# A change to a kernel

A Trainium2 kernel in raw Bass. Each change is traced through the code before it is run; then its result is given, and at the end why.

## The inputs

The reference program's inputs, by name, type and shape:

~~~text
x: float32 [2, 1024, 256]
ctx_1024: float32 [2, 77, 256]
fside_1x16xSxS2_0: float32 [1, 16, 1024, 77]
mask_BxS2_bk0: bool [2, 77]
g_xattn: float32 [4]
g_ffn: float32 [4]
L0_xattn_Wq: float32 [256, 256]
L0_xattn_bq: float32 [256]
L0_xattn_Wk: float32 [256, 256]
L0_xattn_bk: float32 [256]
L0_xattn_Wv: float32 [256, 256]
L0_xattn_bv: float32 [256]
L0_xattn_Wp: float32 [256, 256]
L0_xattn_bp: float32 [256]
L0_ffn_W_fc: float32 [1024, 256]
L0_ffn_b_fc: float32 [1024]
L0_ffn_A_fc: float32 [16, 256]
L0_ffn_B_fc: float32 [1024, 16]
L0_ffn_W_proj: float32 [256, 1024]
L0_ffn_b_proj: float32 [256]
L0_ffn_A_proj: float32 [16, 1024]
L0_ffn_B_proj: float32 [256, 16]
L1_xattn_W_a: float32 [256, 256]
L1_xattn_W_p: float32 [100, 256]
L1_xattn_V_p: float32 [1, 100]
L1_ffn_ln_g: float32 [256]
L1_ffn_ln_b: float32 [256]
L1_ffn_w_qkv_l: float32 [256, 1536]
L1_ffn_w_out_l: float32 [512, 256]
L1_ffn_null_q: float32 [256]
L1_ffn_rt_q: float32 [1, 256]
L1_ffn_rt_kv: float32 [1, 256]
L1_ffn_rms_g: float32 [256]
L1_ffn_w_q_h: float32 [256, 512]
L1_ffn_w_kv_h: float32 [256, 8, 128]
L1_ffn_null_kv: float32 [2, 8, 64]
L1_ffn_w_out_h: float32 [512, 256]
L2_xattn_w_sim: float32 [768]
L2_xattn_b_sim: float32 [1]
L2_xattn_W_qv: float32 [1024, 256]
L2_xattn_b_qv: float32 [256]
L2_ffn_wf: float32 [256, 256]
L2_ffn_uf: float32 [256, 256]
L2_ffn_bf: float32 [256]
L2_ffn_wi: float32 [256, 256]
L2_ffn_ui: float32 [256, 256]
L2_ffn_bi: float32 [256]
L2_ffn_wc: float32 [256, 256]
L2_ffn_uc: float32 [256, 256]
L2_ffn_bc: float32 [256]
L2_ffn_wo: float32 [256, 256]
L2_ffn_uo: float32 [256, 256]
L2_ffn_bo: float32 [256]
L2_ffn_in_c: float32 [256]
L3_xattn_q_w: float32 [256, 256]
L3_xattn_q_b: float32 [256]
L3_xattn_k_w: float32 [256, 256]
L3_xattn_k_b: float32 [256]
L3_xattn_v_w: float32 [256, 256]
L3_xattn_v_b: float32 [256]
L3_xattn_o_w: float32 [256, 256]
L3_xattn_o_b: float32 [256]
L3_ffn_gate_w: float32 [16, 256]
L3_ffn_w1: float32 [16, 256, 128]
L3_ffn_w3: float32 [16, 256, 128]
L3_ffn_w2: float32 [16, 128, 256]
~~~

## The kernel

This version passes the check below. Parts that the changes do not touch are left out, as marked.

~~~python
from contextlib import ExitStack
import numpy as np
import concourse.bass as bass
from concourse import mybir
F32 = mybir.dt.float32
BF16 = mybir.dt.bfloat16
U8 = mybir.dt.uint8
I32 = mybir.dt.int32
ALU = mybir.AluOpType
ACT = mybir.ActivationFunctionType
AX = mybir.AxisListType
P = 128
B, S, D = 2, 1024, 256
NT = B * S // P
# ... lines 15 to 32 left out
NE, TOP, INTER = 16, 4, 128
# ... lines 34 to 36 left out
PACKS = {
# ... lines 38 to 47 left out
    "H": [("gate", DC * NE)],
# ... lines 49 to 51 left out
LOADS = {"A": 32, "B": 32 + 16 * 16, "C": 64, "D": 32, "E": 32, "F": 32, "G": 32, "H": 96}
# ... lines 53 to 60 left out
        self.eng, self.sem, self.base, self.k, self.i, self.per = eng, sem, 0, 0, None, 0
# ... lines 62 to 85 left out
TOTALS = {
    "xn_ready": {"A": 16, "B": 16, "C": 16, "D": 16, "E": 16, "F": 16, "G": 16, "H": 16},
    "xT_ps": {"A": 8, "B": 8, "C": 8, "D": 16, "E": 8, "F": 8, "G": 8, "H": 8},
    "xT_ready": {"A": 8, "B": 8, "C": 8, "D": 16, "E": 8, "F": 8, "G": 8, "H": 8},
    "x_new": {"A": 16, "B": 16, "C": 16, "D": 16, "E": 16, "F": 16, "G": 16, "H": 16},
    "y_ps": {"A": 16, "B": 16, "C": 16, "D": 16, "E": 16, "F": 8, "G": 16, "H": 16},
    "var": {"A0": 1, "A1": 1, "B0": 1, "B1": 1, "C": 1, "D": 2, "E": 1, "F": 1, "G": 1, "H": 1},
    "std": {"A0": 1, "A1": 1, "B0": 1, "B1": 1, "C": 1, "D": 2, "E": 1, "F": 1, "G": 1, "H": 1},
# ... lines 94 to 111 left out
def done(layer, name):
    total = 0
    for each, count in TOTALS[name].items():
        if each == layer:
            return total
        total += count
def build(nc, ins, out):
    ctx = ExitStack()
    with ctx:
# ... lines 121 to 123 left out
        def sem(name):
            if name not in sems:
                sems[name] = ctx.enter_context(nc.semaphore(name))
            return sems[name]
# ... lines 128 to 148 left out
        for name in ("G", "H"):
# ... lines 150 to 167 left out
        def carve(specs, base=work, at=0):
            views = {}
            for name, dims in specs:
# ... lines 171 to 176 left out
                elif len(dims) == 3:
                    v = v.rearrange("p (a b c) -> p a b c", a=dims[0], b=dims[1])
                elif len(dims) == 4:
# ... lines 180 to 183 left out
        NJ = B * S * TOP // P + NE
# ... lines 185 to 200 left out
        A = carve([("xn", (B, D)), ("xnT", (DC, B * P)), ("qT", (2, DC, B * P)), ("sub", (2, HPC * SC)),
                   ("p", (2, HPC * (SC + 1))), ("pT", (2, NCHUNK * P)), ("oT", (B, DC * P)), ("gb", (D,)),
                   ("mx", (2, HPC)), ("sum", (2, HPC)), ("rs", (2, HPC)), ("em", (NU, HPC)), ("nm", (NT, 1))])
# ... lines 204 to 225 left out
        def mask_bias_sp(sp):
# ... lines 227 to 229 left out
            sp.wait_ge(sem("x_new"), NT + done("A", "x_new"))
# ... lines 231 to 251 left out
        def heads16_pe(pe, L):
# ... lines 253 to 295 left out
            def queries(n, co):
# ... lines 297 to 300 left out
                if updated > 0:
                    pe.wait_ge(s("x_new"), updated + done(L, "x_new"))
# ... lines 303 to 355 left out
            def project(g):
# ... lines 357 to 359 left out
                if g:
                    pe.wait_ge(s("x_new"), g + done(L, "x_new"))
# ... lines 362 to 378 left out
            for g in range(NG16 + 2):
# ... lines 380 to 411 left out
                if L == "G" and g == NG16:
                    pe.wait_ge(sem("H_in"), LOADS["H"])
# ... lines 414 to 571 left out
        def heads16_dve(dve, L):
# ... lines 573 to 623 left out
            def weigh_sum(k):
                dve.wait_ge(s("p_ready"), k + 1 + done(L, "p_ready"))
                link(ve.tensor_reduce(A["sum"][:, k % 2, :], weights_of(L, k), AX.X, ALU.add))
                ve.reciprocal(A["rs"][:, k % 2, :], A["sum"][:, k % 2, :]).then_inc(s("rs_ready"), 1)
            def update(g):
                n, b = divmod(g, B)
                dve.wait_ge(s("y_ps"), g + 1 + done(L, "y_ps"))
                finish(n + b * HT, Y_REG, None, {"A": 0, "G": 3}[L], None, s("x_new"))
# ... lines 632 to 642 left out
            for g in range(NG16 + 2):
# ... lines 644 to 651 left out
                if L == "A" and g == NG16:
                    dve.wait_ge(s("x_new"), B * B_EARLY.stop + done(L, "x_new"))
# ... lines 654 to 721 left out
        def ffn_quant_pool(pool, q):
# ... lines 723 to 732 left out
            elif step == 1:
                link(gp.tensor_scalar(d, d, high, low, ALU.min, ALU.max))
            elif step == 2:
# ... lines 736 to 772 left out
        def ffn_lora_proj(pe):
            lo = pk["lora"]
            pe.wait_ge(sem("x_new"), NT + done("A", "x_new"))
# ... lines 776 to 780 left out
        def ffn_pe(pe):
# ... lines 782 to 790 left out
            def pair(n, more, first=False):
# ... lines 792 to 803 left out
                for b in range(B):
                    pe.wait_ge(sem("x_new"), nth(n, B, b) - B + done("B", "x_new"))
# ... lines 806 to 833 left out
        def ffn_dve(dve):
            def pair(n, more):
# ... lines 836 to 838 left out
                for b in range(B):
                    dve.wait_ge(sem("y_ps"), nth(n, B, b) + done("B", "y_ps"))
                    finish(n + b * HT, ps[:, 5 + b, 0:D], rw["B"]["bproj"], 4, BW["tmp"][:, b, :], sem("x_new"))
# ... lines 842 to 857 left out
        def local_pe(pe):
# ... lines 859 to 902 left out
            def weigh(g, r):
                pe.wait_ge(sem("aT_ready"), 2 * g + r + 1 + done("C", "aT_ready"))
                if g and r:
                    pe.wait_ge(sem("x_new"), 6 + done("C", "x_new"))
# ... lines 907 to 968 left out
        def local_dve(dve):
# ... lines 970 to 1012 left out
            def update(g, r, k):
# ... lines 1014 to 1019 left out
                if g == 0:
                    link(add)
                    ve.bn_stats(stats[:, t, :], x[:, t, :]).then_inc(sem("x_new"), 1)
                else:
                    add.then_inc(sem("x_new"), 1)
# ... lines 1025 to 1045 left out
        EW = carve([("xn", (2, B, D)), ("hqT", (2, DC * B * P)), ("ehT", (2, DC * B * P)), ("aT", (3, B * P)), ("RT", (DC, B * SC)),
                    ("srow", (B * SC,)), ("sim", (HT, B, SC)), ("mx", (HT, B)), ("sum", (HT, B)), ("wgt", (B, HT)), ("wr", (B, HT)),
# ... lines 1048 to 1052 left out
        def sim_pe(pe):
# ... lines 1054 to 1099 left out
            def from_weighed(i, b):
                y = ps[:, 4 + i % 2 * 2 + b, 0:D]
                if i >= 2:
                    pe.wait_ge(sem("x_new"), nth(i - 2, B, b) + done("E", "x_new"))
# ... lines 1104 to 1203 left out
        def sim_dve(dve):
# ... lines 1205 to 1232 left out
            def sums(h):
                dve.wait_ge(sem("E_exp"), h + 1)
                link(ve.tensor_reduce(half(EW["sum"], h), half(EW["sim"], h), AX.X, ALU.add))
                link(ve.reciprocal(half(EW["sum"], h), half(EW["sum"], h)))
            def weights(h):
                ve.tensor_tensor(half(EW["sim"], h), half(EW["sim"], h), per_tile(half(EW["sum"], h)),
# ... lines 1239 to 1243 left out
            def update(i):
                for b in range(B):
                    dve.wait_ge(sem("y_ps"), nth(i, B, b) + done("E", "y_ps"))
                    finish(i + b * HT, ps[:, 4 + i % 2 * 2 + b, 0:D], rw["E"]["bqv"], 2, EW["tmp"][:, b, :], sem("x_new"))
# ... lines 1248 to 1408 left out
        def rnn_dve(dve):
# ... lines 1410 to 1451 left out
            def update(s):
                for j in range(FJ):
                    dve.wait_ge(sem("F_h_ready"), s * FJ + j + 1)
                    for b in range(B):
                        finish(s * FJ + j + b * HT, GW["y"][:, j, b, :], None, 6, None, sem("x_new"))
# ... lines 1457 to 1471 left out
        NR = NG * HT
        PAD = HT // 2
        RT = carve([("s", (NG, HT)), ("u", (NG, HT)), ("sc", (NG, HT)), ("pos", (NG, HT)), ("one", (NG, HT)), ("sel", (NG, HT)),
# ... lines 1475 to 1477 left out
                    ("flow", (P,)), ("group", (NR,)), ("turned", (NR,)), ("which", (NG,)), ("col", (6,)),
# ... lines 1479 to 1488 left out
        LW = carve([("qT", (HC, S)), ("p", (2, 4, 2 * P)), ("pT", (2, 8 * P)), ("oT", (HC, P)), ("nm", (2, 4)), ("sum", (2, 4)),
# ... lines 1490 to 1519 left out
        HWK = carve([("qT", (HC, NQ)), ("selT", (2, S)), ("p", (2, 2, NKV)), ("pT", (2, 2 * NKV)), ("oT", (HC, P)), ("routed", (2, D)),
                     ("gnull", (D,)), ("A", (2, P)), ("nsn", (2, H8)), ("top", (2, 2)), ("nm", (2, 2)), ("dn", (2, 2)), ("sum", (2, 2)),
# ... lines 1522 to 1535 left out
        def light_dve(dve, update_local):
# ... lines 1537 to 1555 left out
            group, turned, which = RT["group"][0:NR], RT["turned"][0:NR], RT["which"][0:NR]
# ... lines 1557 to 1590 left out
            def route_setup():
# ... lines 1592 to 1596 left out
                half = group.rearrange("p (g t) -> p g t", g=NG)
# ... lines 1598 to 1605 left out
                link(ve.tensor_scalar(flow[:, 0:NR], group, 0.0, NEG, ALU.is_equal, ALU.mult))
# ... lines 1607 to 1617 left out
            def rounds(first, count):
                for k in range(first, first + count):
# ... lines 1620 to 1626 left out
                    share = ve.scalar_tensor_tensor(out=flow[:, 0:NR], in0=turned, scalar=1.0, in1=group, op0=ALU.mult, op1=ALU.mult,
# ... lines 1628 to 1651 left out
            def search(r):
# ... lines 1653 to 1657 left out
                link(ve.scalar_tensor_tensor(out=RT["group"], in0=turned_, scalar=RT["need"], in1=RT["above"], op0=ALU.is_ge, op1=ALU.mult,
# ... lines 1659 to 1718 left out
            def choose(i, slot):
# ... lines 1720 to 1722 left out
                elif step == SEARCHES - 1:
                    search_end()
                elif step == SEARCHES:
                    mark()
                elif step == SEARCHES + 1:
                    token_pairs()
                elif step == SEARCHES + 2:
                    places()
                    onehots(0, 0, 2)
                elif step == SEARCHES + 3:
                    onehots(0, 2, 5)
                elif step == SEARCHES + 4:
                    onehots(0, 5, HT)
                elif step < 2 * HT - 1:
# ... lines 1737 to 1751 left out
            def weigh_sum(n, u):
                dve.wait_ge(sem("p_ready"), nth(n, 2, u) + done("D", "p_ready"))
                ve.reciprocal(LW["rs"][:, u, :], LW["sum"][:, u, :]).then_inc(sem("rs_ready"), 1)
# ... lines 1755 to 1766 left out
            def between(b, i, slot):
                if b:
                    choose(i, slot)
                elif i % 2 == 0:
# ... lines 1771 to 1797 left out
            for b in range(B):
                if b == 0:
# ... lines 1800 to 1809 left out
                    dve.wait_ge(sem("x_new"), NT + done("C", "x_new"))
# ... lines 1811 to 1847 left out
        def light_act(act):
# ... lines 1849 to 1880 left out
            def exps(n, u):
                act.wait_ge(sem("D_nm_ready"), nth(n, 2, u))
                for h in range(4):
                    a = nc.scalar.activation(LW["p"][:, u, h, :], ps[:, 1 + 2 * u + h % 2, h // 2 * D:(h // 2 + 1) * D],
                                             ACT.Exp, bias=LW["nm"][:, u, h % 2 * 2 + h // 2:h % 2 * 2 + h // 2 + 1],
                                             accum_out=LW["sum"][:, u, h:h + 1])
# ... lines 1887 to 1957 left out
        def light_pe(pe):
# ... lines 1959 to 1969 left out
            def project_qk(b, g):
# ... lines 1971 to 1974 left out
                if b == 0 and QK_BANK[g % len(QK_BANK)] in (3, 7) and g < len(QK_BANK):
                    pe.wait_ge(sem("x_new"), (HT + 4 if g == 2 else NT) + done("C", "x_new"))
# ... lines 1977 to 2143 left out
        def heavy_dve(dve):
# ... lines 2145 to 2168 left out
            def weigh_sum(b, u):
# ... lines 2170 to 2173 left out
                sum_, pn, rs = (HWK[k][:, u % 2, :] for k in ("sum", "pn", "rs"))
# ... lines 2175 to 2183 left out
            def scatter(b):
                for t in range(HT):
# ... lines 2186 to 2189 left out
                    ve.bn_stats(stats[:, n, :], x[:, n, :]).then_inc(sem("x_new"), 1)
# ... lines 2191 to 2199 left out
            for b in range(B):
# ... lines 2201 to 2206 left out
                for u in range(NHU):
# ... lines 2208 to 2213 left out
                    elif u % 2 == 0:
# ... lines 2215 to 2220 left out
        def heavy_act(act):
# ... lines 2222 to 2240 left out
            def exps(b, u):
                n = b * NHU + u
                act.wait_ge(sem("D_nmh"), n + 1)
                for j in range(2):
                    nc.scalar.activation(HWK["p"][:, u % 2, j, :], ps[:, u % 2 * 2 + j, :], ACT.Exp,
                                         bias=HWK["nm"][:, u % 2, j:j + 1], accum_out=HWK["sum"][:, u % 2, j:j + 1])
# ... lines 2247 to 2274 left out
        def heavy_pe(pe):
# ... lines 2276 to 2299 left out
            def project_q(b):
                pe.wait_ge(sem("D_slots"), 4 * B)
                for c in range(HC):
                    if b and c % 2 == 0:
                        pe.wait_ge(sem("x_new"), c // 2 + 5 + done("D", "x_new"))
# ... lines 2305 to 2309 left out
            def project_v(b, k):
                if k >= 2:
                    pe.wait_ge(sem("D_kh"), nth(b, HC, KH_BANK.index(VH_BANK[k])))
                elif b:
                    pe.wait_ge(sem("x_new"), VH_BANK[k] + 1 + done("D", "x_new"))
# ... lines 2315 to 2367 left out
            def scatter(b, first, last):
                if first == 0:
                    pe.wait_ge(sem("D_routed"), (b + 1) * QC)
                    pe.wait_ge(sem("D_selT"), (b + 1) * 2 * QC)
                for t in range(first, last):
                    if t >= 4:
                        pe.wait_ge(sem("x_new"), b * HT + t - 3 + done("D", "x_new"))
                    for j in range(QC):
                        mm = nc.tensor.matmul(ps[:, 4 + t % 4, 0:D], HWK["selT"][:, j, t * P:(t + 1) * P], HWK["routed"][:, j, :],
                                              start=j == 0, stop=j == QC - 1)
                    mm.then_inc(sem("D_scat_ps"), 1)
            pe.wait_ge(sem("D_x_light"), NT)
            turn_keys(0)
            project_k(0, 0)
            turn_queries(0)
            for b in range(B):
                for c in range(1, HC):
                    project_k(b, c)
                if b:
                    scatter(0, 0, 4)
                project_v(b, 2)
                project_v(b, 3)
                if b:
                    scatter(0, 4, HT)
                project_q(b)
                project_v(b, 0)
                project_v(b, 1)
                null_scores(b)
                scores(b, 0)
                pe.wait_ge(sem("D_vh"), nth(b, KC, KC - 1))
                scores(b, 1)
                for u in range(NHU):
                    if u == 0:
                        pe.wait_ge(sem("D_sn"), b + 1)
                    turn_p(b, u)
                    if u == HC + 1:
                        project_out(b, 0)
                    if u + 2 < NHU:
                        scores(b, u + 2)
                    if b == 0 and u == NHU - 2:
                        turn_keys(1)
                    if b == 0 and u == NHU - 1:
                        turn_queries(1)
                    if u:
                        weigh_v(b, u - 1)
                weigh_v(b, NHU - 1)
                if b == 0:
                    project_k(1, 0)
                project_out(b, 1)
            scatter(B - 1, 0, HT)
        EW2 = DC * 2 * INTER
        EWID = EW2 + D
        MB = big[:, :].rearrange("p (e n) -> p e n", e=NE)
        TPAD, NHOT = HT, 4
        MW = carve([("pr", (NT, NE)), ("gt", (NT, NE)), ("eq", (NT, NE)), ("cum", (NT, NE)), ("mcs", (NT, NE)), ("nm", (NT,)),
                    ("slot", (NT, NE)),
                    ("top", (NT, 8)), ("u8", (NT, 8)), ("c16", (4, NT)), ("hi", (NT, TOP)), ("hi16", (NT * TOP // 2,)), ("lo16", (NT * TOP // 2,)), ("gate", (TOP, NT)),
                    ("id", (NT,)), ("pcol", (1,)), ("ce", (2 * NE,)), ("end", (2 * NE,)), ("off", (2 * NE,)), ("jump", (NE,)),
                    ("xT", (2, DC * P)), ("sg", (2, INTER)), ("act", (2, INTER)), ("actT", (2, P)), ("y", (3, 2, D)),
                    ("hot_lo", (NHOT, TOP * P // 2)), ("hot_hi", (NHOT, TOP * NJ // 2)),
                    ("hot_at", (NHOT, TOP * NJ // 2)), ("ej", (1,))])
        F16 = mybir.dt.float16
        HOT_LO = MW["hot_lo"].bitcast(F16).rearrange("p j (n k) -> p j n k", k=TOP)
        HOT_AT = MW["hot_at"].bitcast(F16).rearrange("p j (n k) -> p j n k", k=TOP)
        HOT_HI = MW["hot_hi"].bitcast(F16).rearrange("p j (n k) -> p j n k", k=TOP)
        HK = carve([("sel_pad", ((TPAD + NT) * NE // 2,)), ("cum0", ((TPAD + NT) * NE // 2,)), ("cum1", ((TPAD + NT) * NE // 2,)),
                    ("start", (NT, NE)), ("one32", (2 * NE,)), ("before", (P // 2,)), ("ones", (P // 2,))], dpack, at_d)
        HN = carve([("lo", (P * TOP // 2,)), ("hi", (NJ * TOP // 2,))], route)
        padded = lambda v: v.bitcast(BF16).rearrange("p (t e) -> p t e", e=NE)
        SEL_PAD, MCUM = padded(HK["sel_pad"]), [padded(HK["cum0"]), padded(HK["cum1"])]
        MSEL = SEL_PAD[:, TPAD:, :]
        BEFORE16, ONES16 = HK["before"].bitcast(BF16), HK["ones"].bitcast(BF16)
        LO16, HI16 = (HN[k].bitcast(F16).rearrange("p (n k) -> p n k", k=TOP) for k in ("lo", "hi"))
        XT_ALL = packs["F"][:, 0:HT * DC * B * P].rearrange("p (n k) -> p n k", n=HT)
        tile_idx = sb("tile_idx", [P, NJ], mybir.dt.uint32)
        back_idx = sb("back_idx", [P, NT, TOP], mybir.dt.uint32)
        expert_at = sb("expert_at", [1, NJ], mybir.dt.int32)
        NFS, NBB = 4, 4
        FIRST_T = NT // 2
        NJT = (B * S * TOP + NE * (P - 1)) // P
        NJ1 = (FIRST_T * P * TOP + NE * (P - 1)) // P
        FETCH_AT = (0, *range(1, NJT, 2), NJT)
        FETCH_GROUPS = [range(a, b) for a, b in zip(FETCH_AT, FETCH_AT[1:])]
        FETCH_ROWS = bias_sb.rearrange("p j n -> p (j n)")[:, 0:NT * D].rearrange("p (r d) -> p r d", d=D)
        fetched = lambda j: FETCH_ROWS[:, j % NT, :]
        BACK_BUF = XT_ALL.rearrange("p n k -> p (n k)").rearrange("p (r d) -> p r d", d=D)
        XT_B, GU_B, AT_B, YT_B, LOGIT_B, RANK_B, COUNT_B, INV_B = (0, 1), (2, 3), (4, 5), (6, 7), 3, 5, 6, 7
        GATE_BANKS = (0, 1, 2, 6)
        gate_bank = lambda n: GATE_BANKS[n % len(GATE_BANKS)]
        COLSUM = ps[:, INV_B, 0:NE]
        EJ_ROW = ps[0:1, COUNT_B, 0:P]
        per_t = lambda v: v.rearrange("p (t o) -> p t o", o=1).to_broadcast([P, NT, NE])
        per_e = lambda v: v.rearrange("p (o e) -> p o e", o=1).to_broadcast([P, NT, NE])
        def gate_turn(pe, n):
            pe.wait_ge(sem("x_new"), B * (n + 1) + done("G", "x_new"))
            if n >= len(GATE_BANKS):
                pe.wait_ge(sem("xT_ready"), nth(n - len(GATE_BANKS), 1, 0) + done("H", "xT_ready"))
            for b in range(B):
                for c in range(DC):
                    mm = nc.tensor.transpose(ps[:, gate_bank(n), c * D + b * P:c * D + (b + 1) * P],
                                             x[:, n + b * HT, c * P:(c + 1) * P], ident)
            mm.then_inc(sem("xT_ps"), 1)
        def gate_colsum(pe):
            for c in range(DC):
                mm = nc.tensor.matmul(COLSUM, ones, pk["H"]["gate"][:, c * NE:(c + 1) * NE], start=c == 0, stop=c == DC - 1)
            mm.then_inc(sem("H_table_ps"), 1)
        def gate_logits(pe, n):
            pe.wait_ge(sem("xT_ready"), nth(n, 1, 0) + done("H", "xT_ready"))
            for b in range(B):
                t = n + b * HT
                for c in range(DC):
                    mm = nc.tensor.matmul(ps[:, LOGIT_B, t * NE:(t + 1) * NE], XT_ALL[:, n, c * D + b * P:c * D + (b + 1) * P],
                                          pk["H"]["gate"][:, c * NE:(c + 1) * NE], start=c == 0, stop=c == DC - 1)
            return mm
        def gate_copy(act, n):
            act.wait_ge(sem("xT_ps"), nth(n, 1, 0) + done("H", "xT_ps"))
            nc.scalar.copy(XT_ALL[:, n, :], ps[:, gate_bank(n), :]).then_inc(sem("xT_ready"), 1)
        IN_LOOP = {}
        def moe_pe(pe):
            gate_turn(pe, 7)
            gate_logits(pe, 4)
            gate_logits(pe, 5)
            gate_logits(pe, 6)
            gate_logits(pe, HT - 1).then_inc(sem("H_table_ps"), 1)
            pe.wait_ge(sem("H_const"), 1)
            pe.wait_ge(sem("H_step"), 2)
            ranks = ps[:, RANK_B, 0:NT * NE].rearrange("p (t e) -> p t e", t=NT)
            nc.tensor.matmul(ranks, BEFORE16, MSEL, start=True, stop=False, skip_group_check=True)
            nc.tensor.matmul(ranks[:, 1:, :], ONES16, MCUM[1][:, TPAD:TPAD + NT - 1, :], start=False, stop=True, skip_group_check=True)
            nc.tensor.matmul(ps[:, COUNT_B, 0:2 * NE].rearrange("p (h e) -> p h e", h=2), ONES16,
                             MCUM[1][:, TPAD + FIRST_T - 1:TPAD + NT:NT - FIRST_T, :], start=True,
                             stop=True).then_inc(sem("H_table_ps"), 1)
            for t in range(NT):
                pe.wait_ge(sem("H_hot"), 2 * t + 2)
                pe.wait_ge(sem("H_hot_scaled"), t + 1)
                for k in range(TOP):
                    mm = nc.tensor.matmul(ps[:, INV_B, 0:NJ], HOT_LO[:, t % NHOT, :, k], HOT_HI[:, t % NHOT, :, k],
                                          start=t == 0 and k == 0, stop=t == NT - 1 and k == TOP - 1)
                mm.then_inc(sem("H_inv_ps"), 1)
                if t == NHOT:
                    pe.wait_ge(sem("H_step"), 4)
                    nc.tensor.transpose(EJ_ROW, MW["ej"], ident).then_inc(sem("H_table_ps"), 1)
            def turn_rows(j):
                for g, group in enumerate(FETCH_GROUPS):
                    if j == group.start:
                        pe.wait_ge(sem(f"H_fetch{g % NFS}"), 16 * sum(len(FETCH_GROUPS[h]) for h in range(g % NFS, g + 1, NFS)))
                if j >= 2:
                    pe.wait_ge(sem("H_xT"), j - 1)
                for c in range(DC):
                    mm = nc.tensor.transpose(ps[:, XT_B[j % 2], c * P:(c + 1) * P], fetched(j)[:, c * P:(c + 1) * P], ident)
                mm.then_inc(sem("H_gT_ps"), 1)
            def gate_up(j, at):
                pe.wait_ge(sem("H_xT"), j + 1)
                if j >= 2:
                    pe.wait_ge(sem("H_act"), j - 1)
                for c in range(DC):
                    mm = nc.tensor.matmul(ps[:, GU_B[j % 2], 0:2 * INTER], MW["xT"][:, j % 2, c * P:(c + 1) * P],
                                          big[:, bass.ds(at + c * 2 * INTER, 2 * INTER)], start=c == 0, stop=c == DC - 1)
                mm.then_inc(sem("H_gu_ps"), 1)
            def turn_act(j):
                pe.wait_ge(sem("H_act"), j + 1)
                if j >= 2:
                    pe.wait_ge(sem("H_aT"), j - 1)
                nc.tensor.transpose(ps[:, AT_B[j % 2], 0:P], MW["act"][:, j % 2, :], ident).then_inc(sem("H_aT_ps"), 1)
            def down(j, at):
                pe.wait_ge(sem("H_aT"), j + 1)
# ... lines 2534 to 2586 left out
        def moe_dve(dve):
# ... lines 2588 to 2595 left out
            norm_std_dve(dve, "H", WHOLE)
# ... lines 2597 to 2604 left out
            fourth = MW["top"][:, :, TOP - 1:TOP].to_broadcast([P, NT, NE])
# ... lines 2606 to 2612 left out
            link(ve.scalar_tensor_tensor(out=eq, in0=cum, scalar=float(TOP), in1=eq, op0=ALU.is_le, op1=ALU.mult))
# ... lines 2614 to 2621 left out
            dve.wait_ge(sem("H_table_ps"), 3)
            ce, end, off, jump = MW["ce"], MW["end"], MW["off"], MW["jump"]
            link(ve.tensor_scalar(ce, ps[:, COUNT_B, 0:2 * NE], 1.0 / P, (P - 1) / (2.0 * P), ALU.mult, ALU.add))
            link(ve.tensor_scalar(ce, ce, MAGIC, None, ALU.add))
            link(ve.tensor_scalar(ce, ce, -MAGIC, None, ALU.add))
            link(ve.tensor_tensor(ce[:, NE:2 * NE], ce[:, NE:2 * NE], ce[:, 0:NE], ALU.subtract))
            link(ve.tensor_tensor_scan(end, HK["one32"], ce, 0.0, ALU.mult, ALU.add))
            link(ve.tensor_tensor(off, end, ce, ALU.subtract))
            ranks = ps[:, RANK_B, 0:NT * NE].rearrange("p (t e) -> p t e", t=NT)
            half = lambda v: v.rearrange("p (o e) -> p o e", o=1).to_broadcast([P, NT - FIRST_T, NE])
            early, late = slice(0, FIRST_T), slice(FIRST_T, NT)
            loose(ve.tensor_tensor(jump, off[:, NE:2 * NE], end[:, 0:NE], ALU.subtract))
            link(ve.scalar_tensor_tensor(out=eq[:, late], in0=ranks[:, late], scalar=1.0 / P, in1=half(ce[:, 0:NE]), op0=ALU.mult, op1=ALU.is_ge))
            link(ve.tensor_tensor(eq[:, late], eq[:, late], half(jump), ALU.mult))
            link(ve.tensor_tensor(eq[:, late], eq[:, late], half(off[:, 0:NE]), ALU.add))
            loose(ve.scalar_tensor_tensor(out=MW["slot"][:, late], in0=eq[:, late], scalar=float(P), in1=ranks[:, late], op0=ALU.mult, op1=ALU.add))
            link(ve.scalar_tensor_tensor(out=MW["slot"][:, early], in0=half(off[:, 0:NE]), scalar=float(P), in1=ranks[:, early], op0=ALU.mult, op1=ALU.add))
            link(ve.scalar_tensor_tensor(out=MW["slot"], in0=MW["slot"], scalar=1.0, in1=MSEL, op0=ALU.add, op1=ALU.mult))
            def tile_experts():
                past = eq[:, 0:2, :].rearrange("p t e -> p (t e)")
                link(ve.tensor_tensor(past, MW["pcol"].to_broadcast([P, 2 * NE]), end, ALU.is_ge))
                link(ve.tensor_reduce(MW["ej"], past, AX.X, ALU.add))
                link(ve.scalar_tensor_tensor(out=MW["ej"], in0=past[:, NE - 1:NE], scalar=-float(NE), in1=MW["ej"], op0=ALU.mult, op1=ALU.add))
                ve.tensor_scalar(MW["ej"], MW["ej"], float(NE - 1), float(EWID), ALU.min, ALU.mult).then_inc(sem("H_step"), 1)
            for t in range(NT):
                loose(ve.max(MW["u8"][:, t, :], MW["slot"][:, t, :]))
            chain_dve.settle()
            u4, hi = MW["u8"][:, :, 0:TOP], MW["hi"]
            hi16, lo16 = (MW[k].bitcast(F16).rearrange("p (t k) -> p t k", k=TOP) for k in ("hi16", "lo16"))
            link(ve.tensor_scalar(hi, u4, 1.0 / P, -(P + 1) / (2.0 * P), ALU.mult, ALU.add))
            link(ve.tensor_scalar(hi, hi, MAGIC, None, ALU.add))
            link(ve.tensor_scalar(hi16, hi, -MAGIC, None, ALU.add))
            link(ve.scalar_tensor_tensor(out=lo16, in0=hi16, scalar=-float(P), in1=u4, op0=ALU.mult, op1=ALU.add))
            for t in range(NT):
                if t >= NHOT:
                    dve.wait_ge(sem("H_inv_ps"), t - NHOT + 1)
                over_n = lambda v, n: v[:, t, :].rearrange("p (o k) -> p o k", o=1).to_broadcast([P, n, TOP])
                ve.tensor_tensor(HOT_AT[:, t % NHOT], HI16, over_n(hi16, NJ), ALU.is_equal).then_inc(sem("H_hot"), 1)
                ve.tensor_tensor(HOT_LO[:, t % NHOT], LO16, over_n(lo16, P), ALU.is_equal).then_inc(sem("H_hot"), 1)
                if t == 1:
                    tile_experts()
                if t == NT - 3:
                    dve.wait_ge(sem("H_table_ps"), 4)
                    ve.tensor_copy(expert_at[:, :], EJ_ROW[:, 0:NJ]).then_inc(sem("H_step"), 1)
            chain_dve.settle()
            dve.wait_ge(sem("H_inv_ps"), NT)
            ve.tensor_copy(tile_idx[:, :], ps[:, INV_B, 0:NJ]).then_inc(sem("H_step"), 1)
            def product(j):
                dve.wait_ge(sem("H_silu"), j + 1)
                ve.tensor_tensor(MW["act"][:, j % 2, :], MW["sg"][:, j % 2, :], ps[:, GU_B[j % 2], INTER:2 * INTER],
                                 ALU.mult).then_inc(sem("H_act"), 1)
            def take_aT(j):
                dve.wait_ge(sem("H_aT_ps"), j + 1)
                ve.tensor_copy(MW["actT"][:, j % 2, :], ps[:, AT_B[j % 2], 0:P]).then_inc(sem("H_aT"), 1)
            def take_y(j):
                i = j // 2
                dve.wait_ge(sem("H_y_ps"), j + 1)
                if j % 2 == 0 and i >= 3:
                    dve.wait_ge(sem(f"H_out{i % 3}"), 16 * (i // 3))
                ve.tensor_copy(MW["y"][:, i % 3, j % 2, :], ps[:, YT_B[j % 2], 0:D]).then_inc(sem("H_y"), 1)
            def weights(m):
                if m == 0:
                    ve.tensor_scalar(back_idx[:, :, :], u4, -1.0, None, ALU.add).then_inc(sem("H_step"), 1)
                elif m == 1:
                    link(ve.tensor_tensor(eq, pr, MSEL, ALU.mult))
                elif m == 2:
                    link(ve.tensor_reduce(c16[:, 3, :], eq, AX.X, ALU.add))
                elif m == 3:
                    link(ve.reciprocal(c16[:, 3, :], c16[:, 3, :]))
                elif m == 4:
                    link(ve.tensor_scalar(c16[:, 3, :], c16[:, 3, :], gates[:, 7:8], None, ALU.mult))
                elif m == 5:
                    link(ve.tensor_tensor(pr, pr, per_t(c16[:, 3, :]), ALU.mult))
                elif m < 6 + 3 * TOP:
                    k, step = (m - 6) // 3, (m - 6) % 3
                    if step == 0:
                        link(ve.tensor_copy(c16[:, 0, :], u4[:, :, k]))
                        link(ve.tensor_tensor(eq, MW["slot"], per_t(c16[:, 0, :]), ALU.is_equal))
                    elif step == 1:
                        link(ve.tensor_tensor(eq, eq, pr, ALU.mult))
# ... lines 2702 to 2708 stand in the diff
                if k < TOP - 1:
                    link(add)
                else:
                    add.then_inc(sem("x_new"), 1)
            product(0)
            for j in range(NJT):
                if j + 1 < NJT:
                    product(j + 1)
                take_aT(j)
                if j:
                    take_y(j - 1)
                if j >= 4:
                    weights(j - 4)
                if j in IN_LOOP:
                    add_back(*IN_LOOP[j])
            take_y(NJT - 1)
            for n in range(len(IN_LOOP), NT * TOP):
                add_back(n // TOP, n % TOP)
        def moe_const_pool(pool):
            gp = nc.gpsimd
            pool.wait_ge(sem("x_new"), NT + done("D", "x_new"))
            pool.wait_ge(sem("const_in"), 48)
            for v in (SEL_PAD, MCUM[0], MCUM[1]):
                gp.memset(v[:, 0:TPAD, :], 0.0)
            gp.memset(HK["one32"], 1.0)
            gp.memset(HK["start"][:, :, 1:NE], 1.0)
            gp.memset(HK["start"][:, :, 0:1], 0.0)
            slots = pk["const"]["slots"]
            each_k = lambda v, n: v.rearrange("p (n o) -> p n o", o=1).to_broadcast([P, n, TOP])
            for out16, in32 in ((BEFORE16, pk["const"]["before"]), (ONES16, ones), (LO16, each_k(slots[:, 1:P + 1], P)),
                                (HI16, each_k(slots[:, 0:NJ], NJ))):
                made = gp.tensor_scalar(out16, in32, 1.0, 0.0, ALU.mult, ALU.add)
            made.then_inc(sem("H_const"), 1)
        def moe_pool(pool):
            gp = nc.gpsimd
            pool.wait_ge(sem("rows_out"), 64)
            pool.wait_ge(sem("H_step"), 6)
            def fetch(j):
                g = next(g for g, group in enumerate(FETCH_GROUPS) if j in group)
                if j == FETCH_GROUPS[g].start and g >= NFS:
                    pool.wait_ge(sem("H_gT_ps"), FETCH_GROUPS[g - NFS].stop)
                gp.indirect_dma_start(out=fetched(j), out_offset=None, in_=hall_rows[:, :],
                                      in_offset=bass.IndirectOffsetOnAxis(ap=tile_idx[:, j:j + 1], axis=0)
                                      ).then_inc(sem(f"H_fetch{g % NFS}"), 16)
            def back(t, k):
                tiles = 2 * ((NJ1 + 1) // 2) if t < FIRST_T else NJT
                if t >= NBB and k == 0:
# ... lines 2756 to 2762 stand in the diff
            early = [(t, k) for t in range(FIRST_T) for k in range(TOP)]
            for j in range(NJT):
                fetch(j)
            pool.wait_ge(sem("H_step"), 7)
            stored((NJ1 + 1) // 2)
            for t, k in early:
                back(t, k)
            stored((NJT + 1) // 2)
            for t in range(FIRST_T, NT):
                for k in range(TOP):
                    back(t, k)
        def moe_sp(sp):
            out_v = out.rearrange("b (t p) d -> p (b t) d", p=P)
            for b in range(B):
                sp.wait_ge(sem("xn_ready"), (b + 1) * HT + done("H", "xn_ready"))
                sp.dma_start(hall_rows.rearrange("(t p) d -> p t d", p=P)[:, b * HT:(b + 1) * HT], hall[:, b * HT:(b + 1) * HT, :]
                             ).then_inc(sem("rows_out"), 16)
            for i in range((NJT + 1) // 2):
                n = min(2, NJT - 2 * i)
# ... lines 2782 to 2791 stand in the diff
        def _(sp):
            def load_x(tiles, name):
                for b in range(B):
                    sp.dma_start(x[:, b * HT + tiles.start:b * HT + tiles.stop, :],
                                 ins["x"][b, tiles.start * P:tiles.stop * P, :].rearrange("(t p) d -> p t d", p=P)).then_inc(sem(name), 16)
            load_x(FIRST, "x_in")
            sp.dma_start(packs["const"][:, :], ins["const"]).then_inc(sem("const_in"), 16)
            sp.dma_start(ctxT[:, :, :], ins["ctxT"]).then_inc(sem("const_in"), 16)
            sp.dma_start(gates[:, :], ins["gates"].partition_broadcast(P)).then_inc(sem("const_in"), 16)
            def load(name):
                sp.dma_start(packs[name][:, :], ins["pack_" + name]).then_inc(sem(f"{name}_in"), 16)
                if name in ROWS:
                    sp.dma_start(rows[name][:, :], ins["rows_" + name].partition_broadcast(P)).then_inc(sem(f"{name}_in"), 16)
            def load_bands():
                src, at = ins["pack_lora"], 0
                for name, whole, step in (("afc", D, lambda j: j // 2), ("bfcT", F0, lambda j: j % 2),
                                          ("aproj", F0, lambda j: j), ("bprojT", D, lambda j: 0)):
                    n = pk["lora"][name].shape[1]
                    for j in range(4):
                        sp.dma_start(pk["lora"][name][j * HB32:j * HB32 + RANK, :],
                                     src[:, at + step(j) * n:at + (step(j) + 1) * n]).then_inc(sem("B_in"), 16)
                    at += whole
            load("A")
            load_x(REST, "x_rest")
            sp.dma_start(ctxN[:, :, :], ins["ctx"].rearrange("b s d -> s b d")).then_inc(sem("C_in"), 16)
            sp.dma_start(mask8[:, :], ins["maskT"]).then_inc(sem("C_in"), 16)
            sp.dma_start(maskall8[:, :], ins["mask"].rearrange("b s -> (b s)").partition_broadcast(P)).then_inc(sem("C_in"), 16)
            for name in ("B", "C", "D", "E", "F"):
                load(name)
                if name == "B":
                    load_bands()
            mask_bias_sp(sp)
            route_sp(sp)
            sp.wait_ge(sem("x_new"), NT + done("D", "x_new"))
            load("G")
            load("H")
            for k in range(2):
                for c in range(DC):
                    sp.dma_start(MB[:, :, (2 * c + k) * INTER:(2 * c + k + 1) * INTER],
                                 ins[("w1", "w3")[k]][:, :, c, :]).then_inc(sem("H_in"), 16)
            sp.dma_start(MB[:, :, EW2:], ins["w2"]).then_inc(sem("H_in"), 16)
            sp.wait_ge(sem("G_bias_out"), 16 * HT)
            load_bias(sp)
            moe_sp(sp)
        @block.gpsimd
        def _(pool):
            nonlocal chain_pool
            chain_pool = Chain(pool, sem("B_quant"))
            heads16_pool(pool, "A")
            mask_bias_pool(pool)
            route_pool(pool)
            light_pool(pool)
            sim_pool(pool)
            moe_const_pool(pool)
            heads16_pool(pool, "G")
            moe_pool(pool)
        @block.scalar
        def _(act):
            act.wait_ge(sem("const_in"), 48)
            nc.scalar.activation(gates[:, :], gates[:, :], ACT.Tanh).then_inc(sem("gates_ready"), 1)
            norm_act(act, "A0", FIRST)
            heads16_act(act, "A")
            ffn_act(act)
            local_act(act)
            light_act(act)
            heavy_act(act)
            norm_act(act, "E")
            sim_act(act)
            norm_act(act, "F")
            rnn_act(act)
            norm_act(act, "G")
            heads16_act(act, "G")
            norm_act(act, "H")
            moe_act(act)
        @block.tensor
        def _(pe):
            heads16_pe(pe, "A")
            ffn_pe(pe)
            local_pe(pe)
            light_pe(pe)
# ... lines 2872 to 2877 left out
        def _(dve):
# ... lines 2879 to 2886 left out
            dve.wait_ge(sem("x_new"), NT + done("A", "x_new"))
            ffn_dve(dve)
            dve.wait_ge(sem("x_new"), NT + done("B", "x_new"))
# ... lines 2890 to 2894 left out
            dve.wait_ge(sem("x_new"), NT + done("D", "x_new"))
            sim_dve(dve)
            dve.wait_ge(sem("x_new"), NT + done("E", "x_new"))
            rnn_dve(dve)
            dve.wait_ge(sem("x_new"), NT + done("F", "x_new"))
            norm_dve(dve, "G")
            heads16_dve(dve, "G")
            dve.wait_ge(sem("x_new"), NT + done("G", "x_new"))
# ... lines 2903 to 2973 left out
~~~

## The check

Each version is built for the chip and then run in the instruction-level simulator with its race detector on. The run must end, and the outputs must be finite and agree with the reference within bounds. A version can fail by a data race, a semaphore race, a deadlock, NaN or inf, wrong values, a read of memory that it has not written, or a refusal by the build. The simulator fills memory that was never written with NaN and refuses most reads of bytes that still belong to an earlier tile.

## Change 1, to the kernel above

~~~diff
--- before.py
+++ after.py
@@ -2702,7 +2702,9 @@
                     else:
                         link(ve.tensor_reduce(MW["gate"][:, k, :], eq, AX.X, ALU.add))
             def add_back(t, k):
-                if k == 0:
+                if t == NT - 1:
+                    dve.wait_ge(sem(f"H_back{k}"), 16 * TOP * len(range(k, t, NBB)) + 16)
+                elif k == 0:
                     dve.wait_ge(sem(f"H_back{t % NBB}"), 16 * TOP * (t // NBB + 1))
                 add = ve.scalar_tensor_tensor(out=x[:, t, :], in0=BACK_BUF[:, t % NBB * TOP + k, :], scalar=MW["gate"][:, k, t:t + 1],
                                               in1=x[:, t, :], op0=ALU.mult, op1=ALU.add)
@@ -2756,7 +2758,7 @@
                     pool.wait_ge(sem("x_new"), t - NBB + 1 + done("H", "x_new"))
                 gp.indirect_dma_start(out=BACK_BUF[:, t % NBB * TOP + k, :], out_offset=None, in_=expert_rows[0:tiles * P, :],
                                       in_offset=bass.IndirectOffsetOnAxis(ap=back_idx[:, t, k:k + 1], axis=0)
-                                      ).then_inc(sem(f"H_back{t % NBB}"), 16)
+                                      ).then_inc(sem(f"H_back{t % NBB if t < NT - 1 else k}"), 16)
             def stored(pairs):
                 for i in range(3):
                     pool.wait_ge(sem(f"H_out{i}"), 16 * len(range(i, pairs, 3)))
@@ -2782,10 +2784,10 @@
                 sp.wait_ge(sem("H_y"), 2 * i + n)
                 sp.dma_start(expert_rows[2 * i * P:(2 * i + n) * P].rearrange("(j p) d -> p j d", p=P),
                              MW["y"][:, i % 3, 0:n]).then_inc(sem(f"H_out{i % 3}"), 16)
-            for i in range(NT // 2):
-                sp.wait_ge(sem("x_new"), 2 * i + 2 + done("H", "x_new"))
-                sp.dma_start(out_v[:, 2 * i:2 * i + 2, :], x[:, 2 * i:2 * i + 2, :]).then_inc(sem("out_done"), 16)
-            sp.wait_ge(sem("out_done"), 16 * (NT // 2))
+            for t in range(NT):
+                sp.wait_ge(sem("x_new"), t + 1 + done("H", "x_new"))
+                sp.dma_start(out_v[:, t:t + 1, :], x[:, t:t + 1, :]).then_inc(sem("out_done"), 16)
+            sp.wait_ge(sem("out_done"), 16 * NT)
         chain_dve = None
         chain_pool = None
         @block.sync
~~~

### Trace

1. The hunks in order.
 - Hunk 1, `add_back` on the vector queue: tile t = NT - 1 waits separately for each k on `H_back{k}`; other tiles keep one wait at k = 0 on `H_back{t % NBB}`.
 - Hunk 2, `back` on the pool queue: the four gathers of the last tile increment `H_back0` to `H_back3`, one each, instead of `H_back3` four times. The `BACK_BUF` slots stay the same.
 - Hunk 3, `moe_sp`: the output goes out in sixteen one-tile DMAs instead of eight two-tile ones; the `x_new` waits and the `out_done` total follow.

2. Constants. NT = 2·1024/128 = 16, TOP = 4, NBB = 4, FIRST_T = 8. The last tile is t = 15, and it uses `BACK_BUF` rows 15 % 4·4 + k = 12 to 15, formerly held by tile 11.

3. Totals on the four semaphores.
 - `H_back0`: tiles 0, 4, 8, 12 give 4·64 = 256, then (15,0) gives 272.
 - `H_back1`: tiles 1, 5, 9, 13, then (15,1): 272.
 - `H_back2`: tiles 2, 6, 10, 14, then (15,2): 272.
 - `H_back3`: tiles 3, 7, 11 give 192, then (15,3): 208.

 The new waits use `16 * TOP * len(range(k, t, NBB)) + 16`. The lengths of range(k, 15, 4) are 4, 4, 4, 3, so the thresholds are 272, 272, 272, 208. Each equals its semaphore's final total, so tile 15 reads each row only after that row's gather. No threshold is out of reach.

4. Could the last tile's gather overwrite rows still being read? `back(15, 0)` passes `pool.wait_ge(sem("x_new"), t - NBB + 1 + done("H", "x_new"))`, that is 12 increments in layer H. `add_back` gives one `x_new` increment per tile at k = TOP - 1, in tile order, so tiles 0 to 11 have been added and rows 12 to 15 are free. (15,1) to (15,3) follow on the same pool queue after that wait. The buffer reuse holds.

5. Do the older waits on the shared semaphores still name only their own tile's gathers? Take t = 12. `add_back(12, 0)` waits `H_back0` >= 16·4·(12//4 + 1) = 256. Before tile 12, `H_back0` is 192 from tiles 0, 4 and 8, all complete, because `back(12, 0)` waited for `x_new` 9 and tile 8's add had passed its own 192 wait. The missing 64 should come from (12,0) to (12,3).

6. What else can raise `H_back0` at that point? (15,0) now adds 16 to it. Its guard is step 4's: `x_new` 12, which says tile 11 was added and nothing about tile 12. Pool issue order near the end:
 - `back(12, 0..3)` after `x_new` 9.
 - `back(13, 0..3)` after `x_new` 10.
 - `back(14, 0..3)` after `x_new` 11.
 - `back(15, 0)` after `x_new` 12.

 No pool instruction between `back(12, 3)` and `back(15, 0)` waits on `H_back0` or on tile 12's add at `x_new` 13. Once the vector queue has finished tile 11, tile 12's gathers may be in flight while (15,0) is issued.

7. A concrete schedule: (12,0), (12,1) and (12,2) land, giving 192 + 48 = 240. (12,3) is still moving. Engines that are through with (12,3) and (15,0) add their increments of both, which fill in for the ones of (12,3) still missing, giving 256. The vector queue passes the wait for tile 12 and later reads row 12 % 4·4 + 3 = 3 of `BACK_BUF` with (12,3) outstanding. These are partial counts: the 16 of one DMA arrive as separate increments from up to sixteen engines.

8. Could issue on one pool queue close this? The Trainium skill's page on DMA states that two DMAs through the same engine are not ordered in completion, that nothing orders DMAs across the 16 engines, and that two DMAs in flight sharing one semaphore let a wait pass before the earlier has landed. For the increments of these gathers on `H_back0`, the queue gives issue order only.

9. How did the version before keep this apart? All gathers on `H_back{t % 4}` belonged to tiles four apart, and tile t + 4 was held until `x_new` t + 1, after tile t's wait and adds. The printed fetch path has the same form: a group g is held by `H_gT_ps` until group g - NFS has been turned, so increments of a later group cannot reach an earlier wait. The new mapping steps outside this arrangement for the last tile.

10. The other shared semaphores.
 - (15,1) shares `H_back1` with tile 13, whose wait is 64·4 = 256; the guard `x_new` 12 does not cover tile 13. Exposed likewise.
 - (15,2) shares `H_back2` with tile 14, wait 256. Exposed likewise.
 - (15,3) shares `H_back3` with tile 11, wait 192; tile 11's add precedes `x_new` 12, so this one is ordered.

11. Is there a deadlock? Pool's last guard needs `x_new` 12, and the vector queue reaches it from gathers already issued. `add_back(15, k)` needs only totals that are reached. `IN_LOOP = {}` puts every add after the product loop, in tile order. None follows.

12. Hunk 3. For t = 0 the sync queue waits `x_new` 1 + done; for t = 7, 8; for t = 15, 16. Each increment rides on the final add of tile t, so `x[:, t:t + 1, :]` is final when read, and later adds write other tiles. `out_v` has 16 tile positions and both sides are [128, 1, 256]. Sixteen DMAs give `out_done` 256, equal to `16 * NT`, and the only wait is for the full total. This closes cleanly.

13. Operands: the vector instruction and the gather keep their operands; only a semaphore name changes, all four names already being in use. Nothing suggests a build refusal.

14. Weighing. The output split and the last tile's own thresholds are sound. The fault is that the waits of tiles 12, 13 and 14 for 256 can be met by the unordered increments of (15,0), (15,1) and (15,2). The mixed increments are present in every build, and a stale `BACK_BUF` row is the possible consequence. The first report expected is the semaphore race at `H_back0`. A data race on `BACK_BUF` is the second reading of the same fault. A pass would require the detector to count same-queue gathers as completing in order.

Verdict before the run: it fails with a semaphore race (chance of passing: 12 in 100).

### Result

The version failed with a semaphore race.

~~~text
SemaphoreRace: DVE (I-14477) waits for semaphore $148 H_back0 >= 256, which can be met by Pool (I-1246) (incremented it to 208), Pool (I-1249) (incremented it to 224), Pool (I-1252) (incremented it to 240), Pool (I-1255) (incremented it to 256) and also by Pool (I-1249) (incremented it to 224), Pool (I-1252) (incremented it to 240), Pool (I-1255) (incremented it to 256), Pool (I-1285) (incremented it to 272): on hardware the wait may pass after either.
~~~

## Trying a fix

Steps 6 and 7 found this fault. The vector wait for tile 12, `H_back0` >= 256, counts I-1246 to I-1255, but I-1285, the gather (15,0), can fill in for one of them. Step 10's `H_back1` and `H_back2` need the same cure: semaphores whose waits precede tile 15.

~~~diff
--- before.py
+++ after.py
@@ -2704,5 +2704,5 @@
             def add_back(t, k):
                 if t == NT - 1:
-                    dve.wait_ge(sem(f"H_back{k}"), 16 * TOP * len(range(k, t, NBB)) + 16)
+                    dve.wait_ge(sem(f"H_fetch{k}"), 16 * sum(len(group) for group in FETCH_GROUPS[k::NFS]) + 16)
                 elif k == 0:
                     dve.wait_ge(sem(f"H_back{t % NBB}"), 16 * TOP * (t // NBB + 1))
@@ -2759,5 +2759,5 @@
                 gp.indirect_dma_start(out=BACK_BUF[:, t % NBB * TOP + k, :], out_offset=None, in_=expert_rows[0:tiles * P, :],
                                       in_offset=bass.IndirectOffsetOnAxis(ap=back_idx[:, t, k:k + 1], axis=0)
-                                      ).then_inc(sem(f"H_back{t % NBB if t < NT - 1 else k}"), 16)
+                                      ).then_inc(sem(f"H_back{t % NBB}" if t < NT - 1 else f"H_fetch{k}"), 16)
             def stored(pairs):
                 for i in range(3):
~~~

Tile 15 now raises `H_fetch0` to `H_fetch3`, from 304, 320, 320, 320 to 320, 336, 336, 336, the new thresholds. Its guard, `x_new` 12, follows `take_y(78)`, hence likely every tensor wait on the fetches. Tiles 12 to 14 regain unmixed semaphores, and no semaphore is added. The risks are a left-out later wait on a fetch semaphore, or a second fault in the output split; both look small. Chance of passing: 90 in 100.

The patched version passed the check.

The pass confirms that moving tile 15's increments removes the reported race; the patched version was not run on a chip. This is a cure, with no added guard. Nothing of the change is given up. Moving (15,3) was not needed, since step 10 found it ordered. That `x_new` 12 follows the tensor waits rests partly on left-out lines, as the forecast's "likely" admits. No run tested the output split alone.

## Why change 1 failed

The rule comes from the message and the Trainium skill's DMA page: DMAs in flight that share one semaphore can let a wait pass early. Among DMAs such as these, an uncounted increment is safe only when ordered after the wait, or after the increments that the wait counted. Before the change, the `x_new` guard ordered each later tile's gathers after the older wait on the same name. In change 1, (15,0) is held only by `x_new` 12, which comes before tile 12's wait, so a chip could read a stale `BACK_BUF` row (not run).

The trace in hindsight. The verdict before the run was right. Steps 6 and 7 decided it, and they hold. Step 7 had (12,3) outstanding where the message leaves out I-1246, likely (12,0); any one of the four serves. The result settles the doubt in step 14 about whether the detector would count same-queue gathers as completing in order: it does not. Step 10's tiles 13 and 14 are not named by the message, but the patched version removes both sharings. Step 11's order of adds rests on `IN_LOOP = {}` not being filled in left-out lines.

To carry over. When a change moves a DMA's increment onto a semaphore that other DMAs already use, check every older wait on it: a guard must show, before the new DMA is issued, that the wait has passed or that the increments it counts have all landed, since queue order does not order completions.
